# A change to a kernel

A Trainium2 kernel in raw Bass. Each change is traced through the code before it is run; then its result is given, and at the end why.

## The inputs

The reference program's inputs, by name, type and shape:

~~~text
L0_attn_a_out: float32 [2, 2048, 128]
L0_attn_a_W_write: float32 [128, 128]
L0_attn_a_W_read: float32 [128, 128]
L0_attn_a_W_beta: float32 [8, 128]
L0_attn_a_decay: float32 [8]
L0_attn_b_Wk: float32 [128, 128]
L0_attn_b_Wv: float32 [128, 128]
L0_attn_b_Wo: float32 [128, 128]
L0_attn_b_freqs: float32 [128]
L0_ffn_gate_w: float32 [128, 8]
L0_ffn_dense_1_w: float32 [8, 512, 128]
L0_ffn_dense_1_b: float32 [8, 512]
L0_ffn_dense_2_w: float32 [8, 128, 256]
L0_ffn_dense_2_b: float32 [8, 128]
~~~

## The kernel

This version passes the check below. Parts that the changes do not touch are left out, as marked.

~~~python
import math
from contextlib import ExitStack
import concourse.bass as bass
from concourse import mybir
F32 = mybir.dt.float32
F32R = mybir.dt.float32r
I32 = mybir.dt.int32
U32 = mybir.dt.uint32
ALU = mybir.AluOpType
ACT = mybir.ActivationFunctionType
AX = mybir.AxisListType.X
P = 128
B, T, D = 2, 2048, 128
H, DH = 8, 16
C = 16
NC = T // C
NT = T // P
CPT = P // C
TILES = B * NT
# ... lines 20 to 26 left out
GATE_LIMIT = LIMIT / (1 + math.exp(-ALPHA * LIMIT))
TWO_PI = 2 * math.pi
PI_A = 6.28125
PI_B = float(int((TWO_PI - PI_A) * 2 ** 20)) / 2 ** 20
PI_C = TWO_PI - PI_A - PI_B
PI_LOW = 3.1415925
MAGIC = 1.5 * 2 ** 23
def build(nc, x, w_write, w_read, w_beta, decay, w_k, w_v, w_o, freqs, gate_w, w1, b1, w2, b2, out):
# ... lines 35 to 40 left out
    cursor = {"small": SMALL, "wt": WT, "xres": XRES, "l2": L2, "trig": L2, "turn": L2 + 24576, "ffn": L2 + 32768, "nat": L2, "chunk": WORK, "early": WORK, "expand": WORK, "split": WORK + 25600}
    limit = {"small": WT, "wt": XRES, "xres": L2, "l2": WORK, "trig": L2 + 32768, "turn": L2 + 32768, "ffn": WORK, "nat": WORK, "chunk": END, "early": WORK + 8704, "expand": WORK + 25600, "split": END}
    def sb(area, name, shape, dt=F32):
        size = 4
        for n in shape[1:]:
            size *= n
        offset = cursor[area]
        cursor[area] += (size + 31) // 32 * 32
        assert cursor[area] <= limit[area], (area, name)
        return nc.alloc_sbuf_tensor_at(name, shape, dt, offset=offset)
    ctx = ExitStack()
    with ctx:
        sems = {}
        def sem(name):
            if name not in sems:
                sems[name] = ctx.enter_context(nc.semaphore(name))
            return sems[name]
# ... lines 58 to 72 left out
        freq_col = sb("small", "freq_col", [P, 1])
        iota8_i = sb("small", "iota8_i", [P, E], I32)
        iota8 = sb("small", "iota8", [P, E])
        half = sb("small", "half", [P, TILES])
# ... lines 77 to 116 left out
        early_w = [sb("early", f"early_w{i}", [P, CPT, 2, DH]) for i in range(2)]
        kinds = ("t", "w", "u")
        ex = [{k: sb("expand", f"ex_{k}{b}", [P, CPT, 2, DH]) for k in kinds} for b in range(B)]
        uw = [sb("expand", f"uw{b}", [P, CPT, 2, DH]) for b in range(B)]
        step = [sb("expand", f"step{b}", [P, CPT, 2, DH]) for b in range(B)]
        wide = [sb("expand", f"wide{b}", [P, 2, DH]) for b in range(B)]
        state = [sb("expand", f"state{b}", [P, CPT, 2, DH]) for b in range(B)]
        ot = [sb("expand", f"ot{b}", [P, P]) for b in range(B)]
        vk_tile = [sb("expand", f"vk_tile{b}", [P, CPT, 2, DH]) for b in range(B)]
        pk_tile = [sb("expand", f"pk_tile{b}", [P, CPT, 2, DH]) for b in range(B)]
        p_tile = [sb("expand", f"p_tile{b}", [P, CPT, 2, DH]) for b in range(B)]
        w1_hi = sb("split", "w1_hi", [D, E * FC * 2, P], F32R)
        w1_lo = sb("split", "w1_lo", [D, E * FC * 2, P], F32R)
        cos_t = sb("trig", "cos_t", [D, T])
        sin_t = sb("trig", "sin_t", [D, T])
        ang = sb("trig", "ang", [D, T])
        turn = sb("trig", "turn", [D, T])
        position = sb("turn", "position", [D, T], I32)
        hrow = sb("ffn", "hrow", [P, GT, D])
        ht = [sb("ffn", f"ht{i}", [D, GW]) for i in range(2)]
        ht_hi = [sb("ffn", f"ht_hi{i}", [D, GW], F32R) for i in range(2)]
        ht_lo = [sb("ffn", f"ht_lo{i}", [D, GW], F32R) for i in range(2)]
        gates = sb("ffn", "gates", [P, GT, E])
        top = sb("ffn", "top", [P, GT, 8])
        topi = sb("ffn", "topi", [P, GT, 8], U32)
        topf = sb("ffn", "topf", [P, GT, 8])
        gap = sb("ffn", "gap", [P, GT])
        odds = sb("ffn", "odds", [P, GT])
        euler = sb("ffn", "euler", [P, GT])
        wsel = sb("ffn", "wsel", [P, 2, GT])
        hot = sb("ffn", "hot", [P, 2, GT, E])
        wrow = [sb("ffn", f"wrow{i}", [P, GT, E]) for i in range(2)]
        wtr = sb("ffn", "wtr", [E, GW])
        vact = [sb("ffn", f"vact{i}", [P, GW]) for i in range(2)]
        gs = [sb("ffn", f"gs{i}", [P, GW]) for i in range(2)]
        hmid = [[sb("ffn", f"hmid{i}{c}", [P, GW]) for c in range(FC)] for i in range(2)]
        htr = sb("ffn", "htr", [D, GW])
        hrow_r = sb("ffn", "hrow_r", [P, GT, D])
        ones_row = sb("ffn", "ones_row", [D, GW])
        vc = sb("ffn", "vc", [D, 2, GW])
        trace = sb("ffn", "trace", [D, 2, GW])
        carry = sb("ffn", "carry", [D, 2])
        keep = sb("ffn", "keep", [D, GROUPS])
        back = sb("ffn", "back", [D, 2, GW])
        retr = sb("ffn", "retr", [D, GW])
        x_chunk = x.rearrange("b (n i) d -> b n i d", i=C)
        x_tile = x.rearrange("b (t p) d -> p (b t) d", p=P)
        out_tile = out.rearrange("b (t p) d -> p (b t) d", p=P)
        def diagonal(tensor, shift, rows):
            return bass.AP(tensor, shift * H * C, [[C * H * C, NC], [H * C + 1, rows], [C, H]])
        def over_pair(operand):
            return operand.unsqueeze(2).to_broadcast([P, CPT, 2, DH])
        def over_width(scale, n):
            return scale.unsqueeze(3).to_broadcast([P, n, H, DH])
        mask = pair_mask[:, :, :].unsqueeze(1).to_broadcast([P, CPT, 2, DH])
        ORDER = ("v", "kb", "kd", "r", "p", "t")
        UNITS = 4 * len(ORDER)
        VECTOR_FROM = 4 * ORDER.index("t")
# ... lines 175 to 186 left out
        EARLY_ROUNDS = range(NT + 1)
        EARLY_SPLIT = 4
        def early_tile(r):
            return slice(r * CPT, (r + 1) * CPT)
        n_w1, n_w2 = E * FC * 2 // 4, E * FC // 4
        W_GROUPS = [(w1n, w1t, 4 * g) for g in range(n_w1)] + [(w2n, w2t, 4 * g) for g in range(n_w2)]
        W_BANK = (5, 4)
        def unit_after(t, b, ahead):
            return t + (b + ahead) // B, (b + ahead) % B
        def exists(t):
            return not isinstance(t, int) or 0 <= t < NT
        def run_slots(engine, slot):
            for t in (-2, -1, 0):
                for b in range(B):
                    slot(t, b)
            with engine.Fori(1, NT - 2) as t:
                for b in range(B):
                    slot(t, b)
            for t in (NT - 2, NT - 1, NT):
                for b in range(B):
                    slot(t, b)
        SPLIT_AT = ((0, 0), (0, 1), (NT - 2, 1), (NT - 1, 0))
        def quarter_of_w1(t, b):
            size = E * FC * 2 // len(SPLIT_AT)
            at = SPLIT_AT.index((t, b))
            return slice(at * size, (at + 1) * size)
        def unrolled_slots(slot):
            for t in range(-2, NT + 1):
# ... lines 215 to 220 stand in the diff
            for i in range(2):
                rotor = not isinstance(g, int) or 1 <= g + i <= GROUPS
                group(g + i, i, rotor, g + i == ALL - 1 if isinstance(g, int) else False)
        def all_groups(engine, first, group):
            first()
            group_pair(0, group)
            with engine.Fori(1, GROUPS // 2) as pair:
                group_pair(pair * 2, group)
            group_pair(GROUPS, group)
            with engine.Fori(GROUPS // 2 + 1, GROUPS - 1) as pair:
                for i in range(2):
                    group(pair * 2 + i, i, False, False)
            group_pair(ALL - 2, group)
        def rotor_k(g):
            return 2 * g + 1
        def next_k(g, rotor):
            return 2 * g + 2 if rotor or isinstance(g, int) and g == 0 else g + GROUPS + 2
        def positive(count):
            return max(count, 1) if isinstance(count, int) else count
        def tile_of(g):
            return (g % GROUPS) * GT
        block = ctx.enter_context(nc.Block())
        @block.sync
        def _(sp):
            for b in range(B):
                sp.dma_start(xc[b][:, 1:C + 1, :], x_chunk[b]).then_inc(sem(f"x_loaded{b}"), 16)
# ... lines 247 to 254 left out
            sp.dma_start(freq_col[:, :], freqs.rearrange("(d a) -> d a", a=1)).then_inc(sem("small_loaded"), 16)
            sp.wait_ge(sem("l2_even"), B * UNITS // 2)
            sp.wait_ge(sem("l2_odd"), B * UNITS // 2)
            sp.wait_ge(sem("early_uw"), NT)
            sp.wait_ge(sem("early_qm"), 2 * NT)
# ... lines 260 to 281 left out
        def _(pool):
# ... lines 283 to 300 left out
            pool.memset(half[:, :], -0.5).then_inc(sem("half"), 1)
            def early_round(r):
                if r < NT:
# ... lines 304 to 313 left out
            for b in range(B):
# ... lines 315 to 322 left out
                    pool.wait_ge(sem("l2_odd"), UNITS // 2)
                    pool.wait_ge(sem("row_added"), C - 2)
                    for r in EARLY_ROUNDS[:EARLY_SPLIT]:
                        early_round(r)
                pool.wait_ge(sem("neg_power"), 1)
                pool.wait_ge(sem("beta"), b + 1)
                if b:
                    early_round(EARLY_SPLIT)
                for delta in range(1, C + 1):
                    rows = C + 1 - delta
                    g = diag[:, delta % 2, :, :]
                    pool.wait_ge(sem("diag"), C * b + delta)
                    if delta < C:
                        low = rows - 1
                        if delta > 1:
                            pool.wait_ge(sem("tri_diag"), (C - 1) * b + delta - 1)
                        pool.tensor_tensor(diag_n[:, 0:low, :], g[:, 0:low, :],
                                           neg_power[:, delta:delta + 1, :].to_broadcast([NC, low, H]),
                                           ALU.mult).then_inc(sem("diag_n"), 1)
                        pool.wait_ge(sem("diag_n"), (C - 1) * b + delta)
                        pool.tensor_tensor(diagonal(tri, delta, low), diag_n[:, 0:low, :], beta[:, delta:C, :],
                                           ALU.mult).then_inc(sem("tri_diag"), 1)
                    pool.tensor_tensor(diagonal(att, delta - 1, rows), g[:, 0:rows, :],
                                       power[:, delta - 1:delta, :].to_broadcast([NC, rows, H]),
                                       ALU.mult).then_inc(sem("diag_used"), 1)
                    if b and EARLY_SPLIT + delta in EARLY_ROUNDS:
# ... lines 349 to 354 stand in the diff
                (t1, b1), t2, t4 = unit_after(t, b, 1), *(unit_after(t, b, ahead)[0] for ahead in (2, 4))
                if exists(t2) and b:
                    pool.wait_ge(sem("uw1"), t2 + 2)
                    pool.wait_ge(sem("qm_mm1"), t2 + 1)
                    pool.tensor_tensor(ex[1]["w"][:, :, :, :], over_pair(uw[1][:, :, 1, :]), mask, ALU.mult).then_inc(sem("ex_w1"), 1)
                if exists(t1):
                    if b1:
                        u_part = uw[1][:, :, 0, :]
                    else:
                        u_part = vk_tile[0][:, :, 0, :]
                        pool.wait_ge(sem("vk_tile0"), 16 * (t1 + 1))
                    pool.wait_ge(sem(f"state_mm{b1}"), t1 * CPT + 1)
                    pool.tensor_tensor(ex[b1]["u"][:, :, :, :], over_pair(u_part), mask, ALU.mult).then_inc(sem(f"ex_u{b1}"), 1)
                if exists(t4) and b:
                    pool.wait_ge(sem("uw_mm1"), t4 + 1)
                    pool.tensor_tensor(ex[1]["t"][:, :, :, :], over_pair(tt[:, 1, bass.ds(t4 * CPT, CPT), :]), mask,
                                       ALU.mult).then_inc(sem("ex_t1"), 1)
                if isinstance(t, int) and (t, b) in SPLIT_AT:
                    part = quarter_of_w1(t, b)
                    pool.wait_ge(sem("w1_hi"), SPLIT_AT.index((t, b)) + 1)
                    pool.tensor_tensor(w1_lo[:, part, :], w1t[:, part, :], w1_hi[:, part, :].bitcast(F32),
                                       ALU.subtract).then_inc(sem("w1_lo"), 1)
                if isinstance(t, int) and (t, b) == (NT - 2, 0):
# ... lines 378 to 383 stand in the diff
                pool.tensor_tensor(rstd[:, 0:GT], var[:, 0:GT], half[:, 0:GT], ALU.pow).then_inc(sem("ln_rstd"), 1)
            def exponential(g):
                pool.wait_ge(sem("gap"), g + 1)
                pool.tensor_tensor(odds[:, :], euler[:, :], gap[:, :], ALU.pow).then_inc(sem("odds"), 1)
            def first():
                pool.memset(euler[:, :], math.e).then_inc(sem("half"), 1)
                pool.wait_ge(sem("half"), 2)
                inverse_deviation(1)
                exponential(0)
# ... lines 393 to 400 stand in the diff
                        pool.wait_ge(sem("retr"), g)
                        pool.tensor_tensor(back[:, k, :], trace[:, k, :], table[:, bass.ds((g - 1) % (GROUPS // B) * GW, GW)],
                                           ALU.mult).then_inc(sem("back"), 1)
# ... lines 404 to 411 stand in the diff
            for name in ("v", "s", "wtr", "uw1", "o_part0", "o_part1"):
                act.sem_inc(sem(name), 1)
            act.dma_start(decay_rows[:, :], decay.rearrange("(a h) -> a h", a=1).to_broadcast([P, H])).then_inc(sem("decay_loaded"), 16)
            for i, w in enumerate((w_write, w_read, w_v, w_o)):
                act.dma_start(wn[:, i, :], w).then_inc(sem("wn_loaded"), 16)
            act.dma_start(wbn[:, :], w_beta).then_inc(sem("wn_loaded"), 16)
            act.wait_ge(sem("decay_floor"), 1)
            act.activation(soft[:, :], soft[:, :], ACT.Exp, scale=-1.0).then_inc(sem("exp_decay"), 1)
            act.wait_ge(sem("exp_decay1"), 1)
            act.activation(soft[:, :], soft[:, :], ACT.Ln).then_inc(sem("log"), 1)
            act.wait_ge(sem("power_arg"), 1)
            act.activation(power[:, :, :], power[:, :, :], ACT.Exp, scale=-1.0).then_inc(sem("power"), 1)
            act.wait_ge(sem("soft_col"), 1)
            act.activation(gamma_col[:, :], soft_col[:, 0:1], ACT.Exp, scale=-float(C)).then_inc(sem("gamma_col"), 1)
            act.wait_ge(sem("x_loaded0"), 2 * 16)
            act.dma_start(w1n[:, :, :].rearrange("p (m k) d -> p m (k d)", k=2),
                          w1.rearrange("e (c p k) d -> p (e c) (k d)", c=FC, k=2)).then_inc(sem("w1_loaded"), 16)
            act.dma_start(w2n[:, :, :].rearrange("d (e c) p -> d e (c p)", c=FC),
                          w2.rearrange("e d f -> d e f")).then_inc(sem("w2_loaded"), 16)
            act.wait_ge(sem("wsmall_mm"), 1)
            act.activation(wsmall[:, :, :].rearrange("p i d -> p (i d)"), bank[5][:, :], ACT.Copy).then_inc(sem("w_evac"), 1)
            act.wait_ge(sem("wbeta_mm"), 1)
            act.activation(w_beta_t[:, :], bank[4][:, 0:H], ACT.Copy).then_inc(sem("wbeta"), 1)
            def early_round(r):
                if r < NT:
                    act.wait_ge(sem("early_uw_mm"), r + 1)
# ... lines 438 to 444 left out
            for b in range(B):
# ... lines 446 to 469 left out
                for unit in range(UNITS * b, UNITS * (b + 1)):
                    if unit % 2 and unit % UNITS >= VECTOR_FROM:
                        continue
                    if unit == 4 * ORDER.index("r"):
                        for g, (_, dest, at) in enumerate(W_GROUPS):
                            act.wait_ge(sem("w_mm"), g + 1)
                            act.activation(dest[:, at:at + 4, :].rearrange("p m d -> p (m d)"), bank[W_BANK[g % 2]][:, :],
# ... lines 477 to 479 left out
                            early_round(r)
                    act.wait_ge(sem("l2_mm"), unit + 1)
                    act.activation(l2_dest(unit), l2_bank(unit), ACT.Copy).then_inc(sem("l2_odd" if unit % 2 else "l2_even"), 1)
            def slot(t, b):
                t3 = unit_after(t, b, 3)[0]
                for n in range(CPT):
                    if exists(t):
                        if n == 0:
                            act.wait_ge(sem(f"y_mm{b}"), t + 1)
                        act.wait_ge(sem(f"wide{b}"), t * CPT + n + 1)
                        act.activation(ot[b][:, n * C:(n + 1) * C], bank[4 + n % 2][:, n // 2 * 32:n // 2 * 32 + C],
                                       ACT.Copy).then_inc(sem(f"o_part{b}"), 1)
                    if n == 6 and isinstance(t, int) and (t, b) in SPLIT_AT:
                        part = quarter_of_w1(t, b)
                        act.activation(w1_hi[:, part, :], w1t[:, part, :], ACT.Copy).then_inc(sem("w1_hi"), 1)
                    if n == CPT - 1 and exists(t3) and not b:
                        act.wait_ge(sem("uw_mm1"), t3 + 2)
                        act.wait_ge(sem("ex_u1"), t3 + 1)
                        act.activation(uw[1][:, :, :, :].rearrange("p n k d -> p (n k d)"), bank[1][:, 0:CPT * 2 * DH],
                                       ACT.Copy).then_inc(sem("uw1"), 1)
            run_slots(act, slot)
            def columns(k, i):
                act.wait_ge(sem("ht_mm"), k)
                act.activation(ht_hi[i][:, :], bank[0][:, :], ACT.Copy).then_inc(sem("ht_hi"), 1)
                act.activation(ht[i][:, :], bank[0][:, :], ACT.Copy).then_inc(sem("ht"), 1)
            def first():
# ... lines 506 to 512 stand in the diff
                for n in range(UP):
                    e, c, k = n // FC, n % FC, n % 2
                    if n == 1:
                        act.wait_ge(sem("wt_mm"), g + 1)
                        act.activation(wtr[:, :], bank[1][0:E, :], ACT.Copy).then_inc(sem("wtr"), 1)
                    if n == 7 and rotor:
                        act.wait_ge(sem("ht_mm"), rotor_k(g))
                        act.activation(htr[:, :], bank[0][:, :], ACT.Copy).then_inc(sem("ht"), 1)
                    if n == 11 and not last:
                        columns(next_k(g, rotor), 1 - i)
                    act.wait_ge(sem("up"), g * UP + n + 1)
                    act.wait_ge(sem("h"), positive(g * UP + n))
                    act.activation(vact[k][:, :], bank[4 + k][:, :], ACT.Identity,
                                   bias=b1v_col[:, e, c:c + 1]).then_inc(sem("v"), 1)
                    act.activation(gs[k][:, :], bank[2 + k][:, :], ACT.Gelu_apprx_sigmoid,
                                   bias=b1_col[:, e, c, 0:1]).then_inc(sem("s"), 1)
                if isinstance(g, int) and g < 2:
                    rotors(g)
            all_groups(act, first, group)
        @block.tensor
        def _(pe):
            for name in ("down", "bt_y_mm", "uw_mm1", "qm_mm1", "state_mm0", "state_mm1", "y_mm0", "y_mm1"):
                pe.sem_inc(sem(name), 1)
            pe.wait_ge(sem("ident"), 1)
            pe.wait_ge(sem("wn_loaded"), 5 * 16)
            for i in range(4):
                mm = pe.transpose(bank[5][:, i * P:(i + 1) * P], wn[:, i, :], ident[:, :])
            mm.then_inc(sem("wsmall_mm"), 1)
            pe.transpose(bank[4][:, 0:H], wbn[:, :], ident[0:H, 0:H]).then_inc(sem("wbeta_mm"), 1)
# ... lines 542 to 545 left out
            PAIRS = [slice(q * 2 * DH, (q + 1) * 2 * DH) for q in range(H // 2)]
# ... lines 547 to 550 left out
            def early_round(r):
                if r < NT:
# ... lines 553 to 567 left out
            for b in range(B):
# ... lines 569 to 589 left out
                for unit in range(UNITS * b, UNITS * (b + 1)):
                    kind, q = ORDER[unit % UNITS // 4], unit % 4
                    if unit == 4 * ORDER.index("r"):
                        pe.wait_ge(sem("w1_loaded"), 16)
                        pe.wait_ge(sem("w2_loaded"), 16)
                        for g, (src, _, at) in enumerate(W_GROUPS):
# ... lines 596 to 599 left out
                            for m in range(4):
                                mm = pe.transpose(bank[W_BANK[g % 2]][:, m * P:(m + 1) * P], src[:, at + m, :], ident[:, :])
# ... lines 602 to 607 left out
                    elif kind == "p":
                        pe.wait_ge(sem("diag_used"), C * (b + 1))
                    elif kind == "t":
# ... lines 611 to 620 left out
            pe.wait_ge(sem("early_qm"), 2 * NT)
# ... lines 622 to 631 left out
            def qm_products(t, b, lo, hi):
                if lo == 0 and hi:
                    pe.wait_ge(sem(f"ex_w{b}"), t + 1)
                    pe.wait_ge(sem(f"pk_tile{b}"), 16 * (t + 1))
                    pe.wait_ge(sem(f"step{b}"), t + 1)
# ... lines 637 to 641 left out
            def chunk_step(t, b, n):
# ... lines 643 to 651 left out
                if n == 0:
                    pe.wait_ge(sem(f"step{b}"), t + 2)
                pe.wait_ge(sem(f"state{b}"), t * CPT + n + 1)
                product(dest, state[b][:, n, :, :], step[b][:, n, :, :].rearrange("p k d -> p (k d)"),
# ... lines 656 to 684 left out
            def up(g, i, n):
                pe.wait_ge(sem("v"), positive(g * UP + n))
                pe.wait_ge(sem("s"), positive(g * UP + n))
                for at, dest in ((2 * n, bank[2 + n % 2]), (2 * n + 1, bank[4 + n % 2])):
                    pe.matmul(dest[:, :], w1_hi[:, at, :], ht_hi[i][:, :], start=True, stop=False)
                    pe.matmul(dest[:, :], w1_hi[:, at, :], ht_lo[i][:, :], start=False, stop=False)
                    mm = pe.matmul(dest[:, :], w1_lo[:, at, :], ht_hi[i][:, :], start=False, stop=True)
                mm.then_inc(sem("up"), 1)
            def down(g, e):
                pe.wait_ge(sem("h"), g * UP + FC * (e + 1) + 1)
# ... lines 695 to 708 left out
            def group(g, i, rotor, last):
# ... lines 710 to 713 left out
                for e in range(E):
                    if e + 1 < E:
                        for c in range(FC):
                            up(g, i, FC * (e + 1) + c)
                            if e == 0 and c == 0:
                                pe.wait_ge(sem("wtr"), g + 2)
                                if rotor or isinstance(g, int) and g == GROUPS + 1:
# ... lines 721 to 724 left out
                    elif not last:
# ... lines 726 to 745 left out
        def _(dve):
# ... lines 747 to 749 left out
            def link(ins):
                linked[0] += 1
                ins.then_inc(sem("vector_link"), 1)
                dve.wait_ge(sem("vector_link"), linked[0])
# ... lines 754 to 756 left out
            dve.tensor_scalar(soft[:, :], soft[:, :], 1.0, None, ALU.add).then_inc(sem("exp_decay1"), 1)
# ... lines 758 to 761 left out
            link(dve.tensor_copy(steps_f[:, :], steps[:, :]))
# ... lines 763 to 768 left out
            link(dve.tensor_tensor(neg_power[:, 0, :], soft[:, :], head_mask[:, :, 0], ALU.mult))
            dve.tensor_reduce(soft_col[:, 0:1], neg_power[:, 0, :], AX, ALU.add).then_inc(sem("soft_col"), 1)
            dve.wait_ge(sem("ident"), 1)
            link(dve.tensor_reduce(pair_mask[:, :, :], head_mask[:, :, :].rearrange("p (q k) d -> p k d q", k=2), AX, ALU.add))
            link(dve.tensor_reduce(rep[:, :], ident[:, :].rearrange("p (h d) -> p d h", h=H), AX, ALU.add))
# ... lines 774 to 777 left out
            link(dve.tensor_scalar(gamma_rep[:, :], rep[:, :], gamma_col[:, :], None, ALU.mult))
            def variance(rows, k):
                even_m, odd_m = stat[:, 0:rows, 1], stat[:, 0:rows, 4]
                dve.wait_ge(sem("ln_stat"), k + 1)
                dve.tensor_tensor(mean[:, 0:rows], even_m, odd_m, ALU.add)
                dve.tensor_tensor(sumsq[:, 0:rows], stat[:, 0:rows, 2], stat[:, 0:rows, 5], ALU.add)
                dve.tensor_tensor(dev[:, 0:rows], even_m, odd_m, ALU.subtract).then_inc(sem("ln_dev"), 1)
# ... lines 785 to 788 left out
                dve.scalar_tensor_tensor(out=sumsq[:, 0:rows], in0=dev[:, 0:rows], scalar=D / 4.0, in1=sumsq[:, 0:rows],
                                         op0=ALU.mult, op1=ALU.add).then_inc(sem("ln_sumsq"), 1)
                dve.wait_ge(sem("ln_sumsq"), k + 1)
                dve.tensor_scalar(var[:, 0:rows], sumsq[:, 0:rows], 1.0 / D, EPS, ALU.mult, ALU.add).then_inc(sem("ln_var"), 1)
# ... lines 793 to 797 left out
            for b in range(B):
                dve.wait_ge(sem(f"x_loaded{b}"), 2 * 16)
                link(dve.tensor_reduce(s17[:, :], xc[b][:, :, :], AX, ALU.add))
                link(dve.tensor_scalar(r17[:, :], s17[:, :], -1.0 / D, None, ALU.mult))
                dve.tensor_tensor(xc[b][:, :, :], xc[b][:, :, :], r17[:, :].unsqueeze(2).to_broadcast([NC, C + 1, D]),
                                  ALU.add).then_inc(sem("centred"), 1)
                dve.wait_ge(sem("sq"), 2 * b + 1)
                link(dve.tensor_reduce(s17[:, :], sq[:, :, :], AX, ALU.add))
                dve.tensor_scalar(s17[:, :], s17[:, :], 1.0 / D, EPS, ALU.mult, ALU.add).then_inc(sem("chunk_var"), 1)
                dve.wait_ge(sem("chunk_std"), b + 1)
                link(dve.reciprocal(r17[:, :], s17[:, :]))
# ... lines 809 to 811 left out
                link(dve.tensor_reduce(s136[:, :, :], sq[:, :, :].rearrange("p i (h d) -> p i h d", h=H), AX, ALU.add))
                dve.tensor_scalar(s136[:, :, :], s136[:, :, :], 1e-24, None, ALU.max).then_inc(sem("head_sq"), 1)
                dve.wait_ge(sem("head_norm"), b + 1)
                link(dve.reciprocal(r136[:, :, :], s136[:, :, :]))
                dve.wait_ge(sem("hx_mm"), 4 * (b + 1))
                keys = xc[b][:, :, :].rearrange("p i (h d) -> p i h d", h=H)
                link(dve.tensor_tensor(keys, keys, over_width(r136[:, :, :], C + 1), ALU.mult))
                def diagonal_sums(delta):
# ... lines 820 to 822 left out
                    link(dve.tensor_tensor(sq[:, 0:rows, :], xc[b][:, delta:C + 1, :], xc[b][:, 0:rows, :], ALU.mult))
                    if C * b + delta > 2:
                        dve.wait_ge(sem("diag_used"), C * b + delta - 2)
                    dve.tensor_reduce(diag[:, delta % 2, 0:rows, :], sq[:, 0:rows, :].rearrange("p i (h d) -> p i h d", h=H),
                                      AX, ALU.add).then_inc(sem("diag"), 1)
# ... lines 828 to 830 left out
                link(dve.tensor_tensor(bgam[:, :, :], beta[:, :, :], power[:, 1:C + 1, :], ALU.mult))
# ... lines 832 to 850 left out
                for k in range(1, C - 1):
                    shape = [NC, C - 1 - k, H, k]
                    a_col = tri[:, k + 1:C, :, k:k + 1].to_broadcast(shape)
                    t_row = tri[:, k:k + 1, :, 0:k].to_broadcast(shape)
                    size = (C - 1 - k) * H * k
                    terms = sq[:, :, :].rearrange("p i d -> p (i d)")[:, 0:size].rearrange("p (i h j) -> p i h j", h=H, j=k)
                    if k > 1:
                        dve.wait_ge(sem("row_added"), steps_done + k - 1)
                    link(dve.tensor_tensor(terms, a_col, t_row, ALU.mult))
                    last = dve.tensor_tensor(tri[:, k + 1:C, :, 0:k], tri[:, k + 1:C, :, 0:k], terms, ALU.add)
                    last.then_inc(sem("row_added"), 1)
                if b:
                    dve.wait_ge(sem("xres_loaded"), 16)
                    for tile in range(TILES):
                        ins = dve.bn_stats(stat[:, tile, :], xres[:, tile, :])
                    ins.then_inc(sem("ln_stat"), 1)
                    variance(TILES, 0)
                l2_evac(first + VECTOR_FROM + 1, first + VECTOR_FROM + 3)
            dve.wait_ge(sem("ln_rstd"), 1)
            dve.scalar_tensor_tensor(out=mean[:, :], in0=mean[:, :], scalar=-1.0, in1=rstd[:, :],
                                     op0=ALU.mult, op1=ALU.mult)
            dve.tensor_scalar(var[:, :], rstd[:, :], 1.0, None, ALU.add).then_inc(sem("res_scale"), 1)
            dve.wait_ge(sem("res_scale"), 1)
            for tile in range(TILES):
                dve.tensor_scalar(xres[:, tile, :], xres[:, tile, :], var[:, tile:tile + 1], mean[:, tile:tile + 1],
                                  ALU.mult, ALU.add).then_inc(sem("res_ready"), 1)
            dve.wait_ge(sem("l2_even"), B * UNITS // 2)
            dve.wait_ge(sem("l2_odd"), B * UNITS // 2)
# ... lines 879 to 907 stand in the diff
                    if exists(t):
                        dve.wait_ge(sem(f"state_mm{b}"), t * CPT + n + 2)
                        dve.tensor_tensor(wide[b][:, :, :], bank[4 + n % 2][:, n // 2 * 32 + DH:n // 2 * 32 + 2 * DH].unsqueeze(1).to_broadcast([P, 2, DH]),
                                          pair_mask[:, :, :], ALU.mult).then_inc(sem(f"wide{b}"), 1)
                        dve.wait_ge(sem(f"wide{b}"), t * CPT + n + 1)
                        dve.transpose(state[b][:, (n + 1) % CPT, :, :].rearrange("p k d -> p (k d)"),
                                      wide[b][:, :, :].rearrange("p k d -> p (k d)")).then_inc(sem(f"state{b}"), 1)
                    if n == 3 and exists(tb):
                        if isinstance(tb, int) and tb == 0:
                            dve.wait_ge(sem("res_ready"), TILES)
                        dve.wait_ge(sem(f"y_mm{bb}"), tb + 2)
                        here = xres[:, bass.ds(tb + bb * NT, 1), :].rearrange("p a d -> p (a d)")
                        dve.tensor_tensor(here, here, bank[6 + bb][:, 0:P], ALU.add).then_inc(sem(f"x1_{bb}"), 1)
                    if n == 5 and exists(t1):
                        if b1:
                            dve.wait_ge(sem("qm_mm1"), t1 + 2)
                            qm = bank[3][:, 0:CPT * 2 * DH].rearrange("p (n k d) -> p n k d", n=CPT, k=2)
                            q_part, m_part = qm[:, :, 0, :], qm[:, :, 1, :]
                        else:
                            dve.wait_ge(sem("vk_tile0"), 16 * (t1 + 1))
                            q_part, m_part = tt[:, 0, bass.ds(t1 * CPT, CPT), :], vk_tile[0][:, :, 1, :]
                        dve.wait_ge(sem(f"state_mm{b1}"), t1 * CPT + 1)
                        dve.tensor_tensor(step[b1][:, :, 0, :], rq[:, b1, bass.ds(t1 * CPT, CPT), :], q_part, ALU.subtract)
                        dve.tensor_tensor(step[b1][:, :, 1, :], gamma_rep[:, :].unsqueeze(1).to_broadcast([P, CPT, DH]), m_part,
                                          ALU.subtract).then_inc(sem(f"step{b1}"), 1)
            run_slots(dve, slot)
            for b in range(B):
                dve.wait_ge(sem(f"x1_{b}"), NT + 1)
            def layernorm_statistics(k, first_tile):
                if not isinstance(k, int) or k > 1:
# ... lines 938 to 943 left out
            def layernorm_rows(k, first_tile, rows):
                dve.wait_ge(sem("ln_rstd"), k + 1)
                for q in range(GT):
                    ins = dve.tensor_scalar(rows[:, q, :], xres[:, bass.ds(first_tile + q, 1), :].rearrange("p a d -> p (a d)"),
                                            mean[:, q:q + 1], rstd[:, q:q + 1], ALU.subtract, ALU.mult)
                ins.then_inc(sem("ln_rows"), 1)
            def best_two(g):
# ... lines 951 to 958 left out
                dve.tensor_tensor(gap[:, :], top[:, :, 1], top[:, :, 0], ALU.subtract).then_inc(sem("gap"), 1)
# ... lines 960 to 964 left out
            def expert_weights(g, i):
                dve.wait_ge(sem("topf"), g + 1)
                shape = [P, GT, E]
                for k in range(TOPK):
                    ins = dve.tensor_tensor(hot[:, k, :, :], iota8[:, :].unsqueeze(1).to_broadcast(shape),
# ... lines 970 to 972 left out
                dve.tensor_scalar(wsel[:, 1, :], odds[:, :], 1.0, None, ALU.add).then_inc(sem("weight_steps"), 1)
# ... lines 974 to 979 left out
                for k in range(TOPK):
                    ins = dve.tensor_tensor(hot[:, k, :, :], hot[:, k, :, :], wsel[:, k, :].unsqueeze(2).to_broadcast(shape), ALU.mult)
                ins.then_inc(sem("hot_w"), 1)
                dve.wait_ge(sem("hot_w"), g + 1)
                dve.tensor_tensor(wrow[i][:, :, :], hot[:, 0, :, :], hot[:, 1, :, :], ALU.add).then_inc(sem("wrow"), 1)
            def columns_low(k, i):
                dve.wait_ge(sem("ht"), k)
                dve.tensor_tensor(ht_lo[i][:, :], ht[i][:, :], ht_hi[i][:, :].bitcast(F32), ALU.subtract).then_inc(sem("ht_lo"), 1)
# ... lines 988 to 993 left out
            def add_expert(g, i, e):
# ... lines 995 to 999 left out
                for q in range(GT):
                    here = xres[:, bass.ds(tile_of(g) + q, 1), :].rearrange("p a d -> p (a d)")
                    ins = dve.scalar_tensor_tensor(out=here, in0=bank[6 + e % 2][:, q * D:(q + 1) * D], scalar=wrow[i][:, q, e:e + 1],
                                                   in1=here, op0=ALU.mult, op1=ALU.add)
                ins.then_inc(sem("added"), 1)
            def finish(g, i, rotor):
                add_expert(g, i, E - 1)
                if rotor:
                    dve.wait_ge(sem("bt_y_mm"), g + 1)
                    here = xres[:, bass.ds(tile_of(g - 1), GT), :].rearrange("p q d -> p (q d)")
                    dve.tensor_tensor(here, here, bank[0][:, :], ALU.add).then_inc(sem("x3"), 1)
            def group(g, i, rotor, last):
# ... lines 1012 to 1014 left out
                def hidden(n):
                    e, c, k = n // FC, n % FC, n % 2
                    dve.wait_ge(sem("v"), g * UP + n + 2)
                    dve.tensor_scalar(vact[k][:, :], vact[k][:, :], 1 + LIMIT, 1 - LIMIT, ALU.min, ALU.max).then_inc(sem("clip"), 1)
                    if c == 0:
                        dve.wait_ge(sem("down"), positive(g * E + e))
                    dve.wait_ge(sem("clip"), g * UP + n + 1)
                    dve.wait_ge(sem("s"), g * UP + n + 2)
                    dve.scalar_tensor_tensor(out=hmid[e % 2][c][:, :], in0=gs[k][:, :], scalar=GATE_LIMIT, in1=vact[k][:, :],
                                             op0=ALU.min, op1=ALU.mult).then_inc(sem("h"), 1)
                def rotate():
                    dve.wait_ge(sem("trig"), 2 if isinstance(g, int) and g == 1 else 4)
                    dve.wait_ge(sem("bt_v_mm"), g)
                    dve.wait_ge(sem("carried"), g)
                    for k, table in enumerate((cos_t, sin_t)):
                        dve.tensor_tensor(vc[:, k, :], bank[1][:, :], table[:, bass.ds((g - 1) % (GROUPS // B) * GW, GW)], ALU.mult).then_inc(sem("rotated"), 1)
                def running_sums():
                    dve.wait_ge(sem("rotated"), 2 * g + 1)
                    dve.wait_ge(sem("carried"), g)
                    dve.wait_ge(sem("retr"), g)
                    for k in range(2):
                        dve.tensor_tensor_scan(trace[:, k, :], ones_row[:, :], vc[:, k, :], carry[:, k:k + 1],
                                               ALU.mult, ALU.add).then_inc(sem(f"trace{k}"), 1)
                    for k in range(2):
                        dve.wait_ge(sem(f"trace{k}"), g)
                    dve.tensor_tensor(carry[:, :], trace[:, :, GW - 1], keep[:, bass.ds(g - 1, 1)].to_broadcast([D, 2]),
# ... lines 1041 to 1050 stand in the diff
                        dve.wait_ge(sem("bias_mm"), g + 1)
                        here = xres[:, bass.ds(tile, GT), :].rearrange("p q d -> p (q d)")
                        dve.tensor_tensor(here, here, bank[0][:, :], ALU.add).then_inc(sem("bias_added"), 1)
                    if n == 15 and not last:
                        expert_weights(g + 1, 1 - i)
                    if n > FC and n % FC == 1:
                        add_expert(g, i, n // FC - 1)
                    if rotor:
                        if n == 1:
                            dve.wait_ge(sem("added"), g * E + 1)
                            layernorm_statistics(rotor_k(g), rotor_tile)
                        if n == 2:
                            layernorm_rows(rotor_k(g), rotor_tile, hrow_r)
                        if n == 7:
                            rotate()
                        if n == 8:
                            running_sums()
                    if not last:
                        if n == 4:
                            if rotor:
                                dve.wait_ge(sem("x3"), g)
                            elif not isinstance(g, int) or g > GROUPS:
                                dve.wait_ge(sem("x3"), GROUPS + 1)
                            layernorm_statistics(next_k(g, rotor), next_tile)
                        if n == 6:
                            layernorm_rows(next_k(g, rotor), next_tile, hrow)
                        if n == 12:
                            columns_low(next_k(g, rotor), 1 - i)
                        if n == 13:
                            best_two(g + 1)
            dve.wait_ge(sem("small_loaded"), 4 * 16)
            link(dve.tensor_scalar(b1v_col[:, :, :], b1_col[:, :, :, 1], 1.0, None, ALU.add))
            dve.memset(ones_row[:, :], 1.0).then_inc(sem("bt_constants"), 1)
            dve.memset(carry[:, :], 0.0).then_inc(sem("bt_constants"), 1)
            dve.memset(keep[:, :], 1.0).then_inc(sem("bt_constants"), 1)
            dve.wait_ge(sem("bt_constants"), 3)
            for b in range(B):
                last_group = (b + 1) * GROUPS // B - 1
                dve.memset(keep[:, last_group:last_group + 1], 0.0).then_inc(sem("bt_constants"), 1)
            dve.wait_ge(sem("bt_constants"), 5)
            dve.wait_ge(sem("half"), 1)
            all_groups(dve, first, group)
            finish(ALL - 1, 1, False)
_INS = ["L0_attn_a_out", "L0_attn_a_W_write", "L0_attn_a_W_read", "L0_attn_a_W_beta", "L0_attn_a_decay",
        "L0_attn_b_Wk", "L0_attn_b_Wv", "L0_attn_b_Wo", "L0_attn_b_freqs", "L0_ffn_gate_w",
        "L0_ffn_dense_1_w", "L0_ffn_dense_1_b", "L0_ffn_dense_2_w", "L0_ffn_dense_2_b"]
def kernel(**inputs):
    import numpy as _np
    import concourse.bacc as _bacc
    from concourse import mybir as _mybir
    from concourse.bass_utils import run_bass_kernel_spmd as _run
    nc = _bacc.Bacc("TRN2", target_bir_lowering=False, num_devices=1)
    arrays, args = {}, []
    for name in _INS:
        a = _np.ascontiguousarray(inputs[name])
        arrays[f"in_{name}_dram"] = a
        args.append(nc.dram_tensor(f"in_{name}_dram", a.shape, _mybir.dt.from_np(a.dtype), kind="ExternalInput").ap())
    args.append(nc.dram_tensor("out_0_dram", (B, T, D), F32, kind="ExternalOutput").ap())
    build(nc, *args)
    r = _run(nc, [arrays], core_ids=[0])
    return r.results[0]["out_0_dram"]
~~~

## The check

Each version is built for the chip and then run in the instruction-level simulator with its race detector on. The run must end, and the outputs must be finite and agree with the reference within bounds. A version can fail by a data race, a semaphore race, a deadlock, NaN or inf, wrong values, a read of memory that it has not written, or a refusal by the build. The simulator fills memory that was never written with NaN and refuses most reads of bytes that still belong to an earlier tile.

## Change 1, to the kernel above

~~~diff
--- before.py
+++ after.py
@@ -215,6 +215,7 @@
                 for b in range(B):
                     slot(t, b)
         QUARTERS = 4
+        ANGLE_STEPS = 14
         UP = E * FC
         ALL = 2 * GROUPS
         def group_pair(g, group):
@@ -349,6 +350,37 @@
                         early_round(EARLY_SPLIT + delta)
             pool.wait_ge(sem("ln_var"), 1)
             pool.tensor_tensor(rstd[:, :], var[:, :], half[:, :], ALU.pow).then_inc(sem("ln_rstd"), 1)
+            def angle_steps(first_count, end):
+                for count in range(first_count, end):
+                    angle_step(count)
+            def angle_step(count):
+                part, at = slice(count // ANGLE_STEPS * T // QUARTERS, (count // ANGLE_STEPS + 1) * T // QUARTERS), count % ANGLE_STEPS
+                a, turns, sine, cosine = ang[:, part], turn[:, part], sin_t[:, part], cos_t[:, part]
+                if count == 0:
+                    pool.wait_ge(sem("positions"), 1)
+                else:
+                    pool.wait_ge(sem("angle_step"), count)
+                if at == 0:
+                    step = pool.tensor_copy(a, position[:, part])
+                elif at == 1:
+                    step = pool.tensor_scalar(a, a, freq_col[:, :], None, ALU.mult)
+                elif at == 2:
+                    step = pool.tensor_scalar(turns, a, 1 / TWO_PI, MAGIC, ALU.mult, ALU.add)
+                elif at == 3:
+                    step = pool.tensor_scalar(turns, turns, MAGIC, None, ALU.subtract)
+                elif at in (4, 6, 8):
+                    step = pool.tensor_scalar(cosine, turns, -(PI_A, PI_B, PI_C)[at // 2 - 2], None, ALU.mult)
+                elif at in (5, 7, 9):
+                    step = pool.tensor_tensor(a, a, cosine, ALU.add)
+                elif at == 10:
+                    step = pool.tensor_scalar(sine, a, PI_LOW, -PI_LOW, ALU.min, ALU.max)
+                elif at == 11:
+                    step = pool.tensor_scalar(cosine, sine, -1.0, None, ALU.mult)
+                elif at == 12:
+                    step = pool.tensor_tensor(cosine, cosine, sine, ALU.max)
+                else:
+                    step = pool.tensor_scalar(cosine, cosine, -1.0, math.pi / 2, ALU.mult, ALU.add)
+                step.then_inc(sem("angle_step"), 1)
             pool.wait_ge(sem("l2_even"), B * UNITS // 2)
             pool.wait_ge(sem("l2_odd"), B * UNITS // 2)
             def slot(t, b):
@@ -378,6 +410,8 @@
                     for side in range(B):
                         pool.wait_ge(sem(f"vk_tile{side}"), 16 * NT)
                     pool.iota(position[:, :], pattern=[[1, T]], base=0, channel_multiplier=0).then_inc(sem("positions"), 1)
+                if isinstance(t, int) and (t, b) == (NT - 1, 1):
+                    angle_steps(0, 14)
             run_slots(pool, slot)
             def inverse_deviation(k):
                 pool.wait_ge(sem("ln_var"), k + 1)
@@ -393,8 +427,12 @@
             def group(g, i, rotor, last):
                 if rotor:
                     inverse_deviation(rotor_k(g))
+                if isinstance(g, int) and g == 0:
+                    angle_steps(14, 22)
                 if not last:
                     inverse_deviation(next_k(g, rotor))
+                if isinstance(g, int) and g == 0:
+                    angle_steps(22, 34)
                 if rotor:
                     for k, table in enumerate((cos_t, sin_t)):
                         pool.wait_ge(sem(f"trace{k}"), g)
@@ -404,8 +442,12 @@
                     pool.wait_ge(sem("back"), 2 * g)
                     pool.wait_ge(sem("bt_y_mm"), g)
                     pool.tensor_tensor(retr[:, :], back[:, 0, :], back[:, 1, :], ALU.add).then_inc(sem("retr"), 1)
+                if isinstance(g, int) and g == 1:
+                    angle_steps(42, 47)
                 if not last:
                     exponential(g + 1)
+                if isinstance(g, int) and g < 2:
+                    angle_steps(*((34, 42), (47, QUARTERS * ANGLE_STEPS))[g])
             all_groups(pool, first, group)
         @block.scalar
         def _(act):
@@ -506,7 +548,7 @@
                 columns(1, 0)
             def rotors(half):
                 part = slice(half * T // 2, (half + 1) * T // 2)
-                act.wait_ge(sem("angles"), (half + 1) * QUARTERS // 2)
+                act.wait_ge(sem("angle_step"), (half + 1) * ANGLE_STEPS * QUARTERS // 2)
                 for table in (sin_t, cos_t):
                     act.activation(table[:, part], table[:, part], ACT.Sin).then_inc(sem("trig"), 1)
             def group(g, i, rotor, last):
@@ -879,29 +921,6 @@
             for b in range(B):
                 dve.memset(state[b][:, 0, :, :], 0.0).then_inc(sem(f"state{b}"), 1)
             dve.wait_ge(sem("early_qm"), 2 * NT)
-            ANGLE_STEPS = 10
-            def angle_step(count):
-                part, at = slice(count // ANGLE_STEPS * T // QUARTERS, (count // ANGLE_STEPS + 1) * T // QUARTERS), count % ANGLE_STEPS
-                a, turns, sine, cosine = ang[:, part], turn[:, part], sin_t[:, part], cos_t[:, part]
-                if count == 0:
-                    dve.wait_ge(sem("positions"), 1)
-                if at == 0:
-                    link(dve.tensor_copy(a, position[:, part]))
-                if at == 1:
-                    link(dve.tensor_scalar(a, a, freq_col[:, :], None, ALU.mult))
-                if at == 2:
-                    link(dve.tensor_scalar(turns, a, 1 / TWO_PI, MAGIC, ALU.mult, ALU.add))
-                if at == 3:
-                    link(dve.tensor_scalar(turns, turns, MAGIC, None, ALU.subtract))
-                if at in (4, 5, 6):
-                    link(dve.scalar_tensor_tensor(out=a, in0=turns, scalar=-(PI_A, PI_B, PI_C)[at - 4], in1=a,
-                                                  op0=ALU.mult, op1=ALU.add))
-                if at == 7:
-                    link(dve.tensor_scalar(sine, a, PI_LOW, -PI_LOW, ALU.min, ALU.max))
-                if at == 8:
-                    link(dve.scalar_tensor_tensor(out=cosine, in0=sine, scalar=-1.0, in1=sine, op0=ALU.mult, op1=ALU.max))
-                if at == 9:
-                    dve.tensor_scalar(cosine, cosine, -1.0, math.pi / 2, ALU.mult, ALU.add).then_inc(sem("angles"), 1)
             def slot(t, b):
                 (t1, b1), (tb, bb) = unit_after(t, b, 1), unit_after(t, b, -1)
                 for n in range(CPT):
@@ -1041,10 +1060,6 @@
                                       ALU.mult).then_inc(sem("carried"), 1)
                 for n in range(UP):
                     hidden(n)
-                    if isinstance(g, int) and g < 2:
-                        share = QUARTERS * ANGLE_STEPS // 2
-                        for count in range(g * share + n * share // UP, g * share + (n + 1) * share // UP):
-                            angle_step(count)
                     if n == 0 and not (isinstance(g, int) and g == 0):
                         finish(g - 1, 1 - i, 2 <= g <= GROUPS + 1 if isinstance(g, int) else rotor)
                     if n == 2:
~~~

### Trace

1. The diff in order:
 - ANGLE_STEPS becomes 14, defined beside QUARTERS.
 - Pool gains `angle_steps` and `angle_step`. They touch `ang`, `turn`, `sin_t`, `cos_t`, `position`, `freq_col` and semaphores `positions` and `angle_step`.
 - Pool slot (NT-1, 1) runs counts 0..13.
 - Pool group 0 runs 14..21, 22..33 and 34..41.
 - Pool group 1 runs 42..46 and 47..55.
 - ScalarE `rotors` waits on `angle_step` instead of `angles`.
 - The VectorE version and its calls in groups 0 and 1 are removed.

2. Counts. NT = 16, CPT = 8, QUARTERS = 4, so there are 56 steps. The ranges 0-14, 14-22, 22-34, 34-42, 42-47 and 47-56 are contiguous. In the last call the tuple indexed by g gives (34, 42) for g = 0 and (47, 56) for g = 1. Step c waits for `angle_step` >= c, and exactly c increments precede it. Count 0 waits for `positions` >= 1. Each wait is for all the increments issued so far on one engine, so no wait can be met by a different increment.

3. ScalarE waits. `(half + 1) * 14 * 4 // 2` gives 28 and 56. Value 28 means quarters 0 and 1 are done, columns 0..1023. Value 56 means all are done. The Sin of half 0 covers columns 0..1023, while pool steps 28 and later write columns from 1024. The halves do not overlap. No `angles` user remains in the printed lines.

4. Does a cycle form in group 0? Pool reaches 34 after `inverse_deviation(next_k)`, which needs `ln_var` from VectorE n = 4, and neither needs `trig`. ScalarE asks for 28 only after its n loop. Pool's `exponential(1)` needs `gap` >= 2, from VectorE n = 13, with no angle wait. In group 1, VectorE `rotate` needs `trig` >= 2, which follows from count 28 in pool group 0. Pool then waits for `trace`, `retr` inputs and `gap` >= 3, while ScalarE waits for 56 only at the end of group 1. VectorE needs `trig` >= 4 only from g = 2. No cycle.

5. Arithmetic and operands. Steps 4..9 multiply `turns` by -PI_A, -PI_B, -PI_C into `cosine`, then add to `a`. The old fused form did the same multiply and add in two operations. Step 10 clips into `sine`, step 11 negates into `cosine`, step 12 takes the maximum, giving |sine|, and step 13 gives pi/2 - |sine|. The values match the old steps. All operands are in SBUF, none in PSUM, and pool already runs `tensor_tensor` and `iota`. The local name `step` is assigned only inside `angle_step`, so the outer list is untouched. Every consecutive pool dependency has a completion wait, which the Trainium skill (GPSIMD Engine Reference) asks for only across cores.

6. Aliasing of `position` and `turn`. The trig tiles take 8192 bytes each, so `turn` starts at L2 + 24576, the same place as `position`. For quarter q, position columns 512q..512q+511 are read at step 14q and overwritten at step 14q+2, with waits between. Other quarters stay intact. Closed.

7. The early start at slot (NT-1, 1) writes columns 0..511 of `cos_t`, `sin_t`, `ang` and `turn` over the l2 area. Are the l2 tiles still read? The last VectorE read is in slot (15, 0), n = 5, with t1 = 15, b1 = 1. Pool slot (15, 0) waits `w1_hi` >= 4. ScalarE issues that fourth increment at n = 6, after waiting `wide0` >= 15*8+7, and VectorE produces that value after the n = 5 subtracts. The skill on VectorE says a next op does not start until the pipe empties, so the old reads are finished. Pool's own `tt` reads end earlier. The `pk_tile` loads of tile 15 precede `qm_mm1`, on which VectorE waited at n = 5. The `p_tile` loads have their lines left out, so nothing is charged to them.

8. Who writes `freq_col` before pool step 1? The writer is `sp.dma_start(freq_col[:, :], ...)` with `.then_inc(sem("small_loaded"), 16)`. The old reader was VectorE, in groups 0 and 1, after `dve.wait_ge(sem("small_loaded"), 4 * 16)`, which stands after `run_slots` and before `all_groups`. That wait served the old read as well as `b1_col`. The new reader is pool in slot (15, 1): `pool.tensor_scalar(a, a, freq_col[:, :], None, ALU.mult)`. Its waits are `positions` >= 1 and `angle_step` >= 1.

9. Does any path carry `small_loaded` to that pool instruction? `positions` is incremented by pool's own `iota`, which follows waits on `vk_tile0` and `vk_tile1`. Those DMAs are other transfers. The skill's DMA page says DMAs are not completion-ordered by issue order; only the full semaphore count shows landing. Besides `positions` and `angle_step`, the pool waits in the slots are `uw1`, `qm_mm1`, `vk_tile0`, `vk_tile1`, `state_mm*`, `uw_mm1` and `w1_hi`. Their printed producers on ScalarE and TensorE show no `small_loaded` wait before the slots. VectorE's wait comes only after its last slot, and pool takes nothing from VectorE after that before step 1. Pool lines 283-300 and some other engine lines are left out, so an unseen wait could order it.

10. Would the later steps be ordered? Pool's `first()` waits `gap` >= 1 through `exponential(0)`. Whatever order that brings arrives after slot (15, 1), so it can cover steps 15, 29 and 43 but not step 1.

11. Weighing. Counts, cycles, arithmetic and the l2 overlap close. The open item is the pool read of `freq_col`: its writer is a DMA whose semaphore the printed code waits on only on VectorE, later. In time the load would have landed long before, so values would be right, but a race detector goes by ordering. The forecast is a data race on `freq_col`, with the left-out lines as the main doubt.

Verdict before the run: it fails with a data race (chance of passing: 36 in 100).

### Result

The version was refused by the build.

~~~text
AssertionError: tensor_tensor on nc.gpsimd: max with in0 dt.float32, in1 dt.float32 and out dt.float32 has no Pool-engine datapath: with a floating-point out the Pool engine runs only pow, or add, subtract and mult on floating-point inputs (neuron-cc: NCC_IBIR766 "the Pool engine only supports pow/add/subtract/mult for float TensorTensor", or NCC_IXCG966 / NCC_IXCG083 when in0 is a 32- or 64-bit integer); use nc.vector.tensor_tensor
  line 207, in run_slots: slot(t, b)
  line 414, in slot: angle_steps(0, 14)
  line 355, in angle_steps: angle_step(count)
  line 380, in angle_step: step = pool.tensor_tensor(cosine, cosine, sine, ALU.max)
~~~

## Trying a fix

The message refuses a GpSimd `tensor_tensor` whose operator is `max` on float32 inputs and output; only pow, add, subtract and mult are allowed there. It is raised at `count` 12 of `angle_steps(0, 14)`, in slot (NT - 1, 1), where the change turned VectorE's fused negate-and-max into two pool steps. The earlier counts, with `tensor_scalar` min and max at 10, were accepted. The repair must supply |sine| without a two-tensor max: 2 * max(sine, 0) - sine does so exactly, in the same two steps. No other printed pool `tensor_tensor` uses max or min. Separately, `freq_col` lost its order when its reader left VectorE, whose wait for `small_loaded` >= 4 * 16 comes first there; the same wait belongs before pool's first angle step.

~~~diff
--- before.py
+++ after.py
@@ -358,4 +358,5 @@
                 a, turns, sine, cosine = ang[:, part], turn[:, part], sin_t[:, part], cos_t[:, part]
                 if count == 0:
+                    pool.wait_ge(sem("small_loaded"), 4 * 16)
                     pool.wait_ge(sem("positions"), 1)
                 else:
@@ -376,7 +377,7 @@
                     step = pool.tensor_scalar(sine, a, PI_LOW, -PI_LOW, ALU.min, ALU.max)
                 elif at == 11:
-                    step = pool.tensor_scalar(cosine, sine, -1.0, None, ALU.mult)
+                    step = pool.tensor_scalar(cosine, sine, 0.0, 2.0, ALU.max, ALU.mult)
                 elif at == 12:
-                    step = pool.tensor_tensor(cosine, cosine, sine, ALU.max)
+                    step = pool.tensor_tensor(cosine, cosine, sine, ALU.subtract)
                 else:
                     step = pool.tensor_scalar(cosine, cosine, -1.0, math.pi / 2, ALU.mult, ALU.add)
~~~

For sine >= 0 the two steps give 2s - s = s, and for sine < 0 they give 0 - s, both exact. Subtract is on the permitted list and the 56 step counts stay. New risks are a refusal of max paired with mult in `tensor_scalar`, and a `small_loaded` transfer issued in left-out lines that itself waits for pool, which is unlikely. The extra wait closes the `freq_col` race. An overlap with the l2 area through left-out `p_tile` loads remains the main doubt. Chance of passing: 77 in 100.

The patched version passed the check.

The run confirms that the build accepts max with mult in a Pool `tensor_scalar` and that the values agree; the patched version was not run on a chip. The max is gone from `tensor_tensor`, so the refusal is cured, with all 56 steps kept. The try says `freq_col` "lost its order", and the forecast speaks of "the `freq_col` race": no run showed one. That wait rests on left-out lines and was not tested alone.

## Why change 1 failed

The build's message gives the rule: with a floating-point output, Pool's `tensor_tensor` runs only pow, or add, subtract and mult on floating-point inputs. Before the change the max was the second op of a `scalar_tensor_tensor` on VectorE, where this Pool rule does not apply. Moving the work and splitting that instruction put the max into a form that Pool lacks.

On a chip. The build refuses this version, so no program exists and nothing reaches a chip.

The trace in hindsight. Step 5 went wrong. It wrote that all operands are in SBUF and that "pool already runs `tensor_tensor` and `iota`", and took the instruction name as proof for every ALU op. The printed Pool `tensor_tensor` calls outside the change use mult, add, subtract and pow; none uses max, so `ALU.max` deserved its own legality check. The split itself was a hint: the VectorE form had max as the second op of a fused instruction.

Steps 8, 9 and 11 made `freq_col` the finding. The build refused the failing version before any race check, so its run says nothing on that race. The patched version adds a wait for `small_loaded` >= 4 * 16 and passes, which does not show whether a race stood there without it. Step 9 itself named the doubt: left-out lines could order the read. Step 7 gave a weak ground for its overlap argument: the pipe drain on VectorE is no fence for data, and a next instruction that is not held starts earlier, so the drain alone does not show that the old reads were finished. The counts in steps 2, 3 and 6 hold.

To carry over. When elementwise work moves from VectorE to Pool, check each ALU op with its instruction form and dtype. Per the build message, a float `tensor_tensor` on Pool takes only pow, add, subtract and mult, so existing `tensor_tensor` calls with other ops prove nothing for max.
